# A change to a kernel

A Trainium2 kernel in raw Bass. Each change is traced through the code before it is run; then its result is given, and at the end why.

## The inputs

From the reference program:

~~~python
kernel_name = 'mk_conv_attn_hybrid_d2_conv_nhwc512_r4_e9dcb6'
~~~

The reference program's inputs, by name, type and shape:

~~~text
x: float32 [8, 48, 48, 128]
L0_conv_W_in: float32 [128, 512]
L0_conv_conv_k: float32 [3, 3, 1, 256]
L0_conv_W_xproj: float32 [256, 40]
L0_conv_W_dt: float32 [8, 256]
L0_conv_b_dt: float32 [256]
L0_conv_A_log: float32 [16]
L0_conv_Dskip: float32 [256]
L0_conv_W_dtN: float32 [256, 16]
L0_conv_b_dtN: float32 [16]
L0_conv_ln_g: float32 [256]
L0_conv_ln_b: float32 [256]
L0_conv_W_out: float32 [256, 128]
L0_conv_b_out: float32 [128]
L1_attn_norm_gamma: float32 [128]
L1_attn_w_qkv: float32 [384, 128]
L1_attn_w_out: float32 [128, 128]
L1_attn_out_gamma: float32 [128]
L1_ffn_Wg: float32 [128, 8]
L1_ffn_W1: float32 [8, 128, 384]
L1_ffn_W2: float32 [8, 384, 128]
L1_ffn_W3: float32 [8, 128, 384]
L1_ffn_b3: float32 [8, 384]
~~~

## The kernel

This version passes the check below. Parts that the changes do not touch are left out, as marked.

~~~python
from contextlib import ExitStack
import numpy as np
import concourse.bass as bass
from concourse import mybir
ALU = mybir.AluOpType
ACT = mybir.ActivationFunctionType
AX = mybir.AxisListType
# ... lines 8 to 13 stand in the diff
DI, NS, RK = 256, 16, 8
HV = DI // P
T = 384
ROWS = T // W
NC = L // T
TT = T // P
NT = L // P
JB = P // NS
NB = DI // JB
QD = 4
NH, DH = 8, 16
# ... lines 25 to 37 stand in the diff
    idx = np.arange(P)
    group = (idx[:, None] // 4 == idx[None, :] // 4).astype(np.float32) / 4
    heads = (idx[:, None] // DH == idx[None, :] // DH).astype(np.float32)
    mean = np.full((P, P), 1.0 / DI, np.float32)
# ... lines 42 to 50 stand in the diff
    with ExitStack() as ctx:
        def sb(name, shape, dt=F32):
            return ctx.enter_context(nc.sbuf_tensor(name, shape, dt))
# ... lines 54 to 60 stand in the diff
        w_z = sb("w_z", [P, DI])
        w_xp = sb("w_xp", [P, HV, RK + 2 * NS])
# ... lines 63 to 65 left out
        w_out = sb("w_out", [P, HV, D])
        b_out, ones = sb("b_out", [1, D]), sb("ones", [1, P])
        vecs = sb("vecs", [P, 16])
        w_qkv = sb("w_qkv", [P, 3 * D])
# ... lines 70 to 77 stand in the diff
        gx = sb("gx", [P, H + 2, W + 2])
        t1 = sb("t1", [P, NT, D])
        big_t = sb("big_t", [P, L])
        big_k = sb("big_k", [P, L])
        big_u = sb("big_u", [P, NT, D])
        qv = sb("qv", [P, 2, NT, D])
# ... lines 84 to 107 left out
        st = sb("st", [P, NT, 6])
        mv = sb("mv", [P, NT, 2])
        r1, r2, nb = (sb(n, [P, NT]) for n in ("r1", "r2", "nb"))
# ... lines 111 to 117 stand in the diff
        ps_dt, ps_x, ps_y, ps_conv = (psum(n) for n in ("ps_dt", "ps_x", "ps_y", "ps_conv"))
        ps_main, ps_h, ps_g, ps_sum = (psum(n) for n in ("ps_main", "ps_h", "ps_g", "ps_sum"))
        class Next:
            def __init__(self, j):
                self.j = j
        class Sem:
            def __init__(self, name, per, unit=1, first=0):
                self.sem = ctx.enter_context(nc.semaphore(name))
                self.per, self.unit, self.first = per, unit, first
            def at(self, i, k):
                if isinstance(i, Next):
                    return i.j * (self.per * self.unit) + (self.first + (self.per + k) * self.unit)
                return i * (self.per * self.unit) + (self.first + k * self.unit)
        banks = [ps_main, ps_h, ps_g, ps_sum]
        MAIN, HB, GB, SB = range(4)
# ... lines 133 to 135 left out
            scan_uses += [f"{name}{c + dc}" for name, n, dc in BESIDE if 0 <= c + dc < NC]
# ... lines 137 to 149 stand in the diff
            aux_of[name] = (b, aux_per[b])
            aux_per[b] += 1
        bank_names = ("main", "h", "g", "sum")
        aux_full = [Sem(f"{bank_names[b]}_full", aux_per[b]) for b in range(4)]
        aux_free = [Sem(f"{bank_names[b]}_free", aux_per[b], first=1) for b in range(4)]
        def aux(name):
            return banks[aux_of[name][0]]
        def free(i, name):
            b, k = aux_of[name]
            return aux_free[b].sem, aux_free[b].at(i, k)
        def full(i, name):
            b, k = aux_of[name]
            return aux_full[b].sem, aux_full[b].at(i, k + 1)
        def read(i, name):
            b, k = aux_of[name]
            return aux_free[b].sem, aux_free[b].at(i, k + 1)
        def fills(name):
            return aux_full[aux_of[name][0]].sem
        def frees(name):
            return aux_free[aux_of[name][0]].sem
# ... lines 170 to 176 left out
        SC = NB * NC
        s_const = Sem("s_const", 0)
        s_half = Sem("s_half", 0)
        s_clear, s_setup, s_rate = Sem("s_clear", 0), Sem("s_setup", 0), Sem("s_rate", 0)
# ... lines 181 to 189 left out
        s_dtread = Sem("s_dtread", SC, first=1)
        s_xrep = Sem("s_xrep", SC)
        s_xread = Sem("s_xread", SC, first=1)
# ... lines 193 to 202 left out
        s_xc = Sem("s_xc", 2 * NC, first=1)
        s_gn = Sem("s_gn", 2)
# ... lines 205 to 212 stand in the diff
        s_qexp = Sem("s_qexp", 1)
        s_q = Sem("s_q", 1)
        s_top, s_topexp = Sem("s_top", 1), Sem("s_topexp", 1)
        act_step, act_post = Sem("act_step", ACT_STEPS[0]), Sem("act_post", ACT_STEPS[1])
# ... lines 217 to 244 stand in the diff
                (state[:, 0:6, :].rearrange("p s t -> p (s t)"), a["conv_k"].broadcast_to([P, 9 * DI])),
                (w_xp[:, :, :], a["w_xp"].rearrange("(h p) n -> p h n", p=P)),
                (w_dtn[:, :, :], a["w_dtn"].rearrange("(h p) n -> p h n", p=P)),
                (w_dt[:, :], a["w_dt"]),
# ... lines 249 to 255 stand in the diff
            n_const = 16 * len(loads)
            def stack(i, c, k):
                s_full, dst_of = ((s_xstack, x_stack), (s_dtstack, dt_stack))[k]
                sp.wait_ge(s_lo.sem, s_lo.at(i, 2 * c + k + 1))
                for part in range(PARTS):
# ... lines 261 to 285 stand in the diff
            image(None, B - 1)
        @block.gpsimd
        def _(pool):
# ... lines 289 to 296 stand in the diff
                        k = NB * c + n
                        pool.wait_ge(s_state.sem, s_state.at(i, k + 1))
# ... lines 299 to 307 stand in the diff
            pe.wait_ge(s_clear.sem, N_CLEAR)
            pe.wait_ge(s_setup.sem, N_SETUP)
            def transposes(i, names, src):
                for g, name in enumerate(names):
                    pe.wait_ge(*free(i, name))
                    for k in range(TT):
                        ins = pe.transpose(aux(name)[:, P * k:P * k + P], src(TT * g + k), eye[:, :])
                    ins.then_inc(fills(name), 1)
# ... lines 316 to 318 left out
            def group_norm(i):
                for k, name in enumerate(("gm", "gv")):
                    pe.wait_ge(*free(i, name))
                    pe.wait_ge(s_gn.sem, s_gn.at(i, k + 1))
                    pe.matmul(aux(name)[:, 0:1], group[:, :], gmv[:, 2 * k:2 * k + 1], start=True, stop=True).then_inc(fills(name), 1)
            def halves(i, name, lhs, rhs, rows=P, inputs=()):
                pe.wait_ge(*free(i, name))
                for x in other_bank(name, *inputs):
                    pe.wait_ge(*read(i, x))
                for hf in range(HV):
                    ins = pe.matmul(aux(name)[0:rows, 0:T], lhs[:, hf, :], rhs[:, hf, :], start=hf == 0, stop=hf == HV - 1)
                ins.then_inc(fills(name), 1)
            def conv(i, c, hf, tap):
                if tap == 0:
                    pe.wait_ge(s_xc.sem, s_xc.at(i, 2 * c + hf))
# ... lines 334 to 398 left out
            def finish(i, c, name):
# ... lines 400 to 407 left out
                if name != "out":
                    src = y if name == "mean" else y_sq
# ... lines 410 to 443 left out
            def attend_context(i):
# ... lines 445 to 451 left out
                ins.then_inc(fills("ctx"), 1)
                pe.wait_ge(*free(i, "ctx2"))
                for x in other_bank("ctx2", "ctx"):
                    pe.wait_ge(*read(i, x))
                pe.matmul(aux("ctx2")[:, 0:D], ctx_t[:, :], w_proj[:, :], start=True, stop=True).then_inc(fills("ctx2"), 1)
            def attend_out(i):
                pe.wait_ge(s_q.sem, s_q.at(i, 1))
                transposes(i, [f"qT{g}" for g in range(NC)], lambda k: qv[:, 0, k, :])
                for g in range(NC):
                    name = f"ao{g}"
                    pe.wait_ge(*free(i, name))
                    for x in other_bank(name, "ctx2", f"qT{g}"):
                        pe.wait_ge(*read(i, x))
# ... lines 465 to 467 left out
                    ins.then_inc(fills(name), 1)
            def route(i):
                for g in range(NC):
                    name = f"uT{g}"
                    pe.wait_ge(s_xn.sem, s_xn.at(i, 2 * NC + g + 1))
                    pe.wait_ge(*free(i, name))
                    for k in range(TT):
                        ins = pe.transpose(aux(name)[:, P * k:P * k + P], big_u[:, TT * g + k, :], eye[:, :])
                    ins.then_inc(fills(name), 1)
                pe.wait_ge(*free(i, "logit"))
                for x in other_bank("logit", *(f"uT{g}" for g in range(NC))):
                    pe.wait_ge(*read(i, x))
# ... lines 480 to 503 stand in the diff
                    for tap in range(9):
                        conv(i, c, hf, tap)
            def first(i, lo, hi):
# ... lines 507 to 526 left out
            with pe.Fori(0, B - 1) as j:
# ... lines 528 to 533 left out
                first(i, 0, 6)
                attend_out(j)
                convs(i, 1)
# ... lines 537 to 560 stand in the diff
            act.wait_ge(s_rate.sem, 2)
# ... lines 562 to 566 left out
            def tie(j, ins):
                count[1] += 1
                ins.then_inc(act_post.sem, 1)
                act.wait_ge(act_post.sem, act_post.at(j, count[1]))
# ... lines 571 to 574 left out
            def evacuate(i, name, dst, src, func=ACT.Copy, **kw):
                act.wait_ge(*full(i, name))
                act.activation(dst, src, func, **kw).then_inc(frees(name), 1)
            roots = [0]
            def root(j, buf):
# ... lines 580 to 582 left out
                act.activation(buf, buf, ACT.Exp, scale=-0.5).then_inc(s_root.sem, 1)
            def load(i):
                logs()
                act.wait_ge(aux_free[MAIN].sem, aux_free[MAIN].at(i, 0))
                image = i.j + 1 if isinstance(i, Next) else i
                rows = a["x"][bass.ds(image, 1)].rearrange("o (k p) d -> p (o k) d", p=P)
# ... lines 589 to 595 stand in the diff
                    evacuate(i, f"xT{g}", gx[:, 1 + ROWS * g:1 + ROWS * g + ROWS, 1:1 + W],
                             aux(f"xT{g}")[:, 0:T].rearrange("p (r w) -> p r w", w=W))
            def group_norm(i):
                group_var = gmv[:, 5:6]
                act.wait_ge(*read(i, "gv"))
                link(i, act.activation(group_var, group_var, ACT.Ln))
                act.activation(group_var, group_var, ACT.Exp, scale=-0.5).then_inc(s_groot.sem, 1)
            def copy_conv(i, c, hf):
# ... lines 604 to 606 left out
                act.activation(xc[:, c % 3, hf, :], ps_conv[:, 0:T], ACT.Copy).then_inc(s_xc.sem, 1)
            def copy_C(i, c):
                if c >= 2:
                    act.wait_ge(s_prod.sem, s_prod.at(i, NB * (c - 1)))
                evacuate(i, f"C{c}", c_rep[:, c % 2, :], aux(f"C{c}")[:, 0:T])
            def copy_B(i, c):
                if c >= 1:
                    act.wait_ge(*read(i, f"dtN{c - 1}"))
# ... lines 615 to 621 left out
            def softplus(i, c, k):
                if k == 0:
                    act.wait_ge(*read(i, f"dt1{c}"))
# ... lines 625 to 634 left out
            def first_part(i, c, k):
# ... lines 636 to 642 left out
                src = dt if k else xc[:, c % 3]
# ... lines 644 to 684 left out
            def finish(i, c, n):
# ... lines 686 to 688 left out
                    inverse_root(i, c, n - 11)
# ... lines 690 to 701 stand in the diff
                    act.wait_ge(s_dtrep.sem, s_dtrep.at(i, k + 1))
                    if k >= 2:
                        act.wait_ge(s_state.sem, s_state.at(i, k - 1))
                    act.activation(decay[:, n % 2, :], ps_dt[:, 0:T], ACT.Exp, scale=decay_rate).then_inc(s_dtread.sem, 1)
# ... lines 706 to 719 left out
            def normalise(i, k, src, dst):
                act.wait_ge(s_coef.sem, s_coef.at(i, k + 1))
                for g in range(NC):
                    for t in range(TT * g, TT * g + TT):
                        ins = act.activation(dst[:, t, :], src[:, t, :], ACT.Identity, bias=nb[:, t:t + 1], scale=r1[:, t:t + 1])
                    ins.then_inc(s_xn.sem, 1)
# ... lines 726 to 729 left out
            def attend_project(i):
# ... lines 731 to 734 left out
                act.wait_ge(s_out.sem, s_out.at(i, 0))
# ... lines 736 to 738 left out
            def attend_context(i):
                for g in (NC - 3, NC - 2, NC - 1):
                    act.wait_ge(*read(i, f"kT{g}"))
                act.wait_ge(s_kmax.sem, s_kmax.at(i, 1))
                act.activation(big_k[:, :], big_k[:, :], ACT.Exp, bias=k_col[:, 0:1], accum_out=k_col[:, 1:2]).then_inc(s_kexp.sem, 1)
                act.wait_ge(s_qsub.sem, s_qsub.at(i, 1))
                act.activation(qv[:, 0], qv[:, 0], ACT.Exp).then_inc(s_qexp.sem, 1)
# ... lines 746 to 752 left out
            def attend_norm(i):
                root(i, r1[:, :])
                ao = big_k[:, :].rearrange("p (k d) -> p k d", d=D)
                normalise(i, 1, ao, ao)
            def route(i):
                root(i, r1[:, :])
                normalise(i, 2, acc, big_u)
                for g in range(NC):
# ... lines 761 to 766 stand in the diff
            def first(i, lo, hi):
# ... lines 768 to 786 left out
            with act.Fori(0, B - 1) as j:
# ... lines 788 to 796 left out
                first(i, 0, 6)
# ... lines 798 to 800 left out
                first(i, 6, 13)
# ... lines 802 to 810 stand in the diff
            count[:], roots[0] = (0, 0), 0
# ... lines 812 to 814 left out
            attend_context(j)
# ... lines 816 to 823 stand in the diff
        @block.vector
        def _(dve):
            dve.wait_ge(s_const.sem, n_const)
            for k, (dst, src) in enumerate(((w_b, w_xp[:, :, RK:RK + NS]), (w_c, w_xp[:, :, RK + NS:RK + 2 * NS]), (w_n, w_dtn[:, :, :]))):
                for hf in range(HV):
                    dve.tensor_copy(dst[:, hf, :].rearrange("p (n j) -> p n j", j=JB),
                                    src[:, hf, :].unsqueeze(2).broadcast_to([P, NS, JB])).then_inc(s_setup.sem, 1)
            taps = state[:, 0:6, :].rearrange("p s t -> p (s t)").rearrange("p (k d) -> p k d", d=DI)
            for tap in range(9):
                dve.tensor_tensor(w_conv[:, tap, :], y[:, 0, 0:DI], taps[:, tap, :], ALU.mult).then_inc(s_setup.sem, 1)
            dve.tensor_scalar(w_qkv[:, :], w_qkv[:, :], norm_gamma, None, ALU.mult).then_inc(s_setup.sem, 1)
            dve.tensor_copy(copy[:, :, :].rearrange("p (s b) m -> p s (b m)", s=2), prod[0:32 * PARTS, 0:2, 0:256]).then_inc(s_setup.sem, 1)
            dve.wait_ge(s_clear.sem, N_CLEAR)
            dve.wait_ge(s_setup.sem, N_SETUP)
            dve.tensor_scalar(vecs[:, 4:8], vecs[:, 4:8], 0.5, None, ALU.mult).then_inc(s_half.sem, 1)
# ... lines 839 to 843 left out
            def tie(j, ins):
                count[1] += 1
                ins.then_inc(dve_post.sem, 1)
                dve.wait_ge(dve_post.sem, dve_post.at(j, count[1]))
            def turn(i):
                for g in range(NC):
                    dve.wait_ge(*read(i, f"xT{g}"))
# ... lines 851 to 876 left out
            def project(i, c, n):
                if n in (2, 14):
                    k = 0 if n == 2 else 1
                    src = dt if k else xc[:, c % 3]
# ... lines 881 to 990 left out
            def attend_context(i):
# ... lines 992 to 1005 left out
                dve.tensor_tensor(q, q, q_max[:, :].unsqueeze(2).broadcast_to([P, NT * NH, DH]), ALU.mult).then_inc(s_q.sem, 1)
                dve.wait_ge(*full(i, "ctx"))
                dve.tensor_tensor(ctx_t[:, :], aux("ctx")[:, 0:D], heads[:, :], ALU.mult).then_inc(frees("ctx"), 1)
                dve.wait_ge(*full(i, "ctx2"))
                dve.tensor_scalar(ctx_o[:, :], aux("ctx2")[:, 0:D], k_col[:, 3:4], DH ** -0.5, ALU.mult, ALU.mult).then_inc(frees("ctx2"), 1)
            def attend_norm(i):
                for g in (NC - 3, NC - 2, NC - 1):
                    dve.wait_ge(*read(i, f"ao{g}"))
                ao = big_k[:, :].rearrange("p (k d) -> p k d", d=D)
                stats(i, 1, ao)
                dve.wait_ge(s_xn.sem, s_xn.at(i, 2 * NC))
                tie(i, dve.tensor_tensor(ao, ao, out_gamma[:, :].unsqueeze(1).broadcast_to([P, NT, D]), ALU.mult))
                tie(i, dve.tensor_tensor(acc, t1[:, :, :], ao, ALU.add))
            def route(i):
                stats(i, 2, acc)
                dve.wait_ge(*full(i, "logit"))
                dve.tensor_copy(logit[:, :, :].rearrange("p k e -> p (k e)"), aux("logit")[:, 0:NT * NE])
                for t in range(NT):
                    ins = dve.max(top[:, t, :], aux("logit")[:, NE * t:NE * t + NE])
                ins.then_inc(frees("logit"), 1)
                dve.wait_ge(*read(i, "logit"))
                dve.tensor_tensor(gw[:, 0, :], top[:, :, 1], top[:, :, 0], ALU.subtract).then_inc(s_top.sem, 1)
                for t in range(NT):
                    ins = dve.max_index(where[:, t, :], top[:, t, :], logit[:, t, :])
                tie(i, ins)
                tie(i, dve.tensor_copy(place[:, :, :], where[:, :, :]))
                dve.wait_ge(s_topexp.sem, s_topexp.at(i, 1))
                tie(i, dve.tensor_scalar(gw[:, 1, :], gw[:, 0, :], 1.0, None, ALU.add))
# ... lines 1034 to 1065 stand in the diff
            def scans(i, j):
                for c in range(NC):
                    scan(i, c, j)
                for n in range(NB):
# ... lines 1070 to 1075 left out
            with dve.Fori(0, B - 1) as j:
# ... lines 1077 to 1082 left out
                first(i, 0, 6)
                attend_norm(j)
# ... lines 1085 to 1092 stand in the diff
            count[:], roots[0] = (0, 0), 0
            attend_start(j)
# ... lines 1095 to 1104 stand in the diff
    from concourse import mybir as _mybir
    from concourse.bass_utils import run_bass_kernel_spmd as _run
    v = {k: _np.asarray(x) for k, x in v.items()}
    s, t, f = "L0_conv_", "L1_attn_", "L1_ffn_"
    halves = lambda x: x.reshape(HV, P).T
    states = lambda x: _np.repeat(x, JB).reshape(P, 1)
    arrays = {
        "x": v["x"].reshape(B, L, D), "w_in": v[s + "W_in"], "conv_k": v[s + "conv_k"].reshape(1, 9 * DI),
        "w_xp": v[s + "W_xproj"], "w_dt": v[s + "W_dt"], "w_dtn": v[s + "W_dtN"], "w_out": v[s + "W_out"],
        "b_out": v[s + "b_out"].reshape(1, D),
        "vecs": _np.concatenate([halves(v[s + "b_dt"]), halves(v[s + "Dskip"]), halves(v[s + "ln_g"]), halves(v[s + "ln_b"]),
# ... lines 1116 to 1123 stand in the diff
    given, aps = {}, {}
    for name in _ORDER:
        x = _np.ascontiguousarray(arrays[name])
# ... lines 1127 to 1132 left out
~~~

## The check

Each version is built for the chip and then run in the instruction-level simulator with its race detector on. The run must end, and the outputs must be finite and agree with the reference within bounds. A version can fail by a data race, a semaphore race, a deadlock, NaN or inf, wrong values, a read of memory that it has not written, or a refusal by the build. The simulator fills memory that was never written with NaN and refuses most reads of bytes that still belong to an earlier tile.

## Change 1, to the kernel above

~~~diff
--- before.py
+++ after.py
@@ -8,6 +8,7 @@
 F32 = mybir.dt.float32
 BF16 = mybir.dt.bfloat16
 U32 = mybir.dt.uint32
+I32 = mybir.dt.int32
 P = 128
 B, H, W, D = 8, 48, 48, 128
 L = H * W
@@ -25,13 +26,19 @@
 NE, F = 8, 384
 MF = F // P
 PARTS = 3
-N_CLEAR, N_SETUP = 3, 17
-ACT_STEPS, DVE_STEPS = (13,4), (63,45)
+N_CLEAR, N_SETUP = 4, 17
+ACT_STEPS, DVE_STEPS = (13,4), (63,59)
 BESIDE = (("dtr", 0, 1), ("dt0", 2, 1), ("dt1", 4, 1), ("mean", 7, -1), ("var", 10, -1), ("B", 12, 1), ("dtN", 14, 1),
           ("C", 16, 1), ("out", 18, -1), ("z0", 20, 1), ("z1", 24, 1))
 CONV_AT = (1, 12)
 FOLD_LAG = 3
-GROUP = 4
+TOP = 2
+NU = (TOP * L + NE * (P - 1)) // P
+NSC = TOP * NT
+TILE0, TILE_STEP, GATHER0 = NSC + 4, 3, 174
+GB_ROWS = 6
+UIN = 4
+WS = 3
 HS = 8
 def constants():
     eye = np.eye(P, dtype=np.float32)
@@ -42,9 +49,12 @@
     r = np.arange(32 * PARTS) % 32
     copy = np.stack([(r[:, None] == JB * b + idx[None, :] % JB) for b in range(4)], 1)
     fold = np.stack([(JB * b + idx[:, None] % JB == np.arange(32)[None, :]) for b in range(4)], 1)
-    iota = np.broadcast_to(np.arange(NE, dtype=np.float32), (P, NE))
+    iota = np.broadcast_to(np.arange(NU, dtype=np.float32), (P, NU))
+    before = (idx[:, None] < idx[None, :]).astype(np.float32)
+    running = np.broadcast_to(np.tile((np.arange(NT) > 0).astype(np.float32), NE), (P, NE * NT))
     return {
-        "eye": eye, "group": group, "heads": heads, "mean": mean, "iota": np.ascontiguousarray(iota),
+        "eye": eye, "group": group, "heads": heads, "mean": mean, "iota": np.ascontiguousarray(iota), "before": before,
+        "full": np.ones((P, P), np.float32), "running": np.ascontiguousarray(running),
         "copy": np.ascontiguousarray(copy.astype(np.float32)), "fold": np.ascontiguousarray(fold.astype(np.float32)),
     }
 def build(nc, a):
@@ -54,7 +64,8 @@
         def psum(name):
             return ctx.enter_context(nc.psum_tensor(name, [P, 512], F32))
         eye, group, heads, mean = (sb(n, [P, P]) for n in ("eye", "group", "heads", "mean"))
-        iota = sb("iota", [P, NE])
+        before, full_ones = sb("before", [P, P]), sb("full_ones", [P, P])
+        iota, running = sb("iota", [P, NU]), sb("running", [P, NE, NT])
         fold = sb("fold", [P, 4, 32])
         copy = sb("copy", [32 * PARTS, 4, P], BF16)
         w_conv = sb("w_conv", [P, 9, DI])
@@ -70,8 +81,7 @@
         w_proj = sb("w_proj", [P, D])
         out_gamma = sb("out_gamma", [P, D])
         w_gate = sb("w_gate", [P, NE])
-        b3 = sb("b3", [P, NE, MF])
-        w1, w3, w2 = (sb(n, [P, 2, F]) for n in ("w1", "w3", "w2"))
+        w_exp = sb("w_exp", [P, WS, 3 * F + MF])
         b_dt, d_skip, ln_g, ln_b = (vecs[:, 2 * k:2 * k + 2] for k in range(4))
         b_dtn, decay_rate, eps_ln, norm_gamma = (vecs[:, k:k + 1] for k in (8, 9, 10, 11))
         x_tok = sb("x_tok", [P, NT, D])
@@ -111,7 +121,13 @@
         q_max, q_sum = sb("q_max", [P, NT * NH]), sb("q_sum", [P, NT * NH])
         k_col = sb("k_col", [P, 4])
         ctx_t, ctx_o = sb("ctx_t", [P, D]), sb("ctx_o", [P, D])
-        logit, top, gate, pick = (sb(n, [P, NT, NE]) for n in ("logit", "top", "gate", "pick"))
+        logit, top = (sb(n, [P, NT, NE]) for n in ("logit", "top"))
+        each = [big_k[:, NE * NT * k:NE * NT * (k + 1)].rearrange("p (e t) -> p e t", e=NE) for k in range(7)]
+        chosen, (both_of, upto, earlier, rank, picked) = each[0:TOP], each[TOP:]
+        tally = sb("tally", [P, 4, NE])
+        owner = big_k[:, NE * NT * 7:NE * NT * 7 + NU * NE].rearrange("p (u e) -> p u e", e=NE)
+        tile_expert, expert_of = sb("tile_expert", [P, NU]), sb("expert_of", [P, NU], I32)
+        pos, row_of = sb("pos", [P, TOP, NT]), sb("row_of", [P, NSC], I32)
         where = sb("where", [P, NT, NE], U32)
         place = sb("place", [P, NT, NE])
         gw = sb("gw", [P, 4, NT])
@@ -137,13 +153,12 @@
         scan_uses += [f"{name}{NC - 1}" for name, n, dc in BESIDE if dc == -1]
         attn_uses = [f"xnT{g}" for g in range(NC)] + [f"kT{g}" for g in range(NC)] + [f"qv{g}" for g in range(NT // 2)]
         attn_uses += [f"ek{g}" for g in range(NC)] + ["ctx", "ctx2"] + [f"qT{g}" for g in range(NC)]
-        attn_uses += [f"ao{g}" for g in range(NC)] + [f"uT{g}" for g in range(NC)] + ["logit"]
-        MO = NE * NC * MF
+        attn_uses += [f"ao{g}" for g in range(NC)] + [f"uT{g}" for g in range(NC)] + ["logit", "rank"]
         placed = [(name, MAIN) for name in scan_uses]
         placed += [(name, (HB, GB, SB)[n % 3]) for n, name in enumerate(attn_uses)]
-        for u in range(MO):
-            placed += [(f"h{u}", HB), (f"g{u}", GB)]
-        placed += [(f"moe{g}", SB) for g in range(NE * NC)]
+        placed += [("T0", HB)]
+        for u in range(NU):
+            placed += [(f"h{u}", HB), (f"g{u}", GB), (f"moe{u}", SB)] + [(f"T{u + 1}", HB)] * (u + 1 < NU)
         aux_of = {}
         aux_per = [0] * 4
         for name, b in placed:
@@ -205,8 +220,15 @@
         s_var = Sem("s_var", 4)
         s_root = Sem("s_root", 4)
         s_groot = Sem("s_groot", 1)
-        s_htanh = Sem("s_htanh", MO)
-        s_gated = Sem("s_gated", MO)
+        s_htanh = Sem("s_htanh", NU)
+        s_sorted = Sem("s_sorted", 2)
+        s_init = Sem("s_init", 0)
+        s_scatter = Sem("s_scatter", NSC, 16)
+        in_slot = [(NU + UIN - 1 - b) // UIN for b in range(UIN)]
+        s_uload = [Sem(f"s_uload{b}", in_slot[b], 16) for b in range(UIN)]
+        s_ostore = [Sem(f"s_ostore{b}", in_slot[b], 16) for b in range(UIN)]
+        s_gather = [Sem(f"s_gather{b}", GB_ROWS, 16) for b in range(NSC // GB_ROWS)]
+        s_added = Sem("s_added", 1, first=1)
         s_coef = Sem("s_coef", 3)
         s_xn = Sem("s_xn", 3 * NC)
         s_qsub = Sem("s_qsub", 1)
@@ -217,28 +239,31 @@
         dve_step, dve_post = Sem("dve_step", DVE_STEPS[0]), Sem("dve_post", DVE_STEPS[1])
         s_kmax = Sem("s_kmax", 1)
         s_kexp = Sem("s_kexp", 1)
-        s_w = [Sem(f"s_w{b}", NE // 2, 48) for b in range(2)]
+        s_w = [Sem(f"s_w{b}", (NU + WS - 1 - b) // WS, 16) for b in range(WS)]
         s_out = Sem("s_out", 1, 16, first=16)
         acc = qv[:, 0]
-        hidden = qv[:, 1].rearrange("p k d -> p (k d)").rearrange("p (s t) -> p s t", t=T)
-        silu = big_k[:, :].rearrange("p (s t) -> p s t", t=T)
-        HID = L // T
-        SLOTS = SC + GROUP + 1
-        assert GROUP * NE * NC == SC
-        def unit_at(k):
-            return MF * (k // GROUP) + k % GROUP if k < SC and k % GROUP < MF else None
-        def sums_at(k):
-            return k // GROUP - 1 if k % GROUP == GROUP - 1 and k >= GROUP else None
-        def add_at(k):
-            return k // GROUP - 2 if k % GROUP == 0 and k >= 2 * GROUP else None
+        qv_rest = qv[:, 1].rearrange("p k d -> p (k d)").rearrange("p (s t) -> p s t", t=F)
+        HID = 4
+        hidden, silu = qv_rest[:, 0:HID], qv_rest[:, HID:HID + 2]
+        tiles = big_t[:, :].rearrange("p (s d) -> p s d", d=D)
+        u_in, u_t, u_out = tiles[:, 0:UIN], tiles[:, UIN:UIN + 3], tiles[:, UIN + 3:2 * UIN + 3]
+        gathered = (big_u[:, :, :], big_k[:, :].rearrange("p (k d) -> p k d", d=D))
+        rows_in = nc.dram_tensor("rows_in", [NU * P, D], F32, kind="Internal").ap()
+        rows_out = nc.dram_tensor("rows_out", [NU * P, D], F32, kind="Internal").ap()
+        def tile_at(k, shift):
+            u, r = divmod(k - TILE0 - shift, TILE_STEP)
+            return u if r == 0 and 0 <= u < NU else None
+        assert TILE0 + TILE_STEP * NU + 4 <= GATHER0 <= SC
         block = ctx.enter_context(nc.Block())
         n_const = 0
+        N_INIT = 16 * -(-NU // NT)
         @block.sync
         def _(sp):
             nonlocal n_const
             loads = [
                 (eye[:, :], a["eye"]), (group[:, :], a["group"]), (heads[:, :], a["heads"]), (mean[:, :], a["mean"]),
-                (iota[:, :], a["iota"]), (fold[:, :, :], a["fold"]),
+                (iota[:, :], a["iota"]), (before[:, :], a["before"]), (full_ones[:, :], a["full"]),
+                (running[:, :, :], a["running"].rearrange("p (e t) -> p e t", e=NE)), (fold[:, :, :], a["fold"]),
                 (prod[0:32 * PARTS, 0:2, 0:256].rearrange("p s t -> p s t"),
                  a["copy"].rearrange("p (s b) m -> p s (b m)", s=2)),
                 (y[:, 0, 0:DI], a["w_in"][:, 0:DI]), (w_z[:, :], a["w_in"][:, DI:2 * DI]),
@@ -249,7 +274,7 @@
                 (w_out[:, :, :], a["w_out"].rearrange("(h p) n -> p h n", p=P)),
                 (b_out[:, :], a["b_out"]), (vecs[:, 0:10], a["vecs"]), (vecs[:, 11:12], a["norm_gamma"]),
                 (w_qkv[:, :], a["w_qkv"]), (w_proj[:, :], a["w_proj"]), (out_gamma[:, :], a["out_gamma"].broadcast_to([P, D])),
-                (w_gate[:, :], a["w_gate"]), (b3[:, :, :], a["b3"]),
+                (w_gate[:, :], a["w_gate"]),
             ]
             for dst, src in loads:
                 sp.dma_start(dst, src).then_inc(s_const.sem, 16)
@@ -261,25 +286,33 @@
                     for q in range(QD):
                         dst = dst_of[32 * part:32 * part + 32, c % 2].rearrange("p (h q) t -> p h q t", q=QD)[:, :, q, :]
                         sp.dma_start(dst, parts[32 * q:32 * q + 32, part]).then_inc(s_full.sem, 16)
-            def weights(j, e):
-                if e < 2:
-                    sp.wait_ge(aux_free[SB].sem, aux_free[SB].at(j, 0))
-                else:
-                    sp.wait_ge(*read(j, f"moe{NC * (e - 1) - 1}"))
-                for dst, src in ((w1, a["w1"]), (w3, a["w3"])):
-                    sp.dma_start(dst[:, e % 2, :], src[e]).then_inc(s_w[e % 2].sem, 16)
-                sp.dma_start(w2[:, e % 2, :].rearrange("p (m d) -> p m d", m=MF),
-                             a["w2"][e].rearrange("(m p) d -> p m d", p=P)).then_inc(s_w[e % 2].sem, 16)
+            def load_tile(j, u):
+                if u == 0:
+                    sp.wait_ge(s_scatter.sem, s_scatter.at(j, NSC))
+                if u >= UIN:
+                    sp.wait_ge(*full(j, f"T{u - UIN}"))
+                sp.dma_start(u_in[:, u % UIN, :], rows_in[P * u:P * u + P, :]).then_inc(s_uload[u % UIN].sem, 16)
+            def store_tile(j, u):
+                if u == 0:
+                    sp.wait_ge(s_added.sem, s_added.at(j, 0))
+                sp.wait_ge(*read(j, f"moe{u}"))
+                sp.dma_start(rows_out[P * u:P * u + P, :], u_out[:, u % UIN, :]).then_inc(s_ostore[u % UIN].sem, 16)
             def image(i, j):
                 for k in range(-NB, SC):
                     c, n = k // NB + 1, k % NB
-                    if j is not None and k == -NB:
-                        weights(j, 0)
-                        weights(j, 1)
                     if i is not None and c < NC and n in (6, 17):
                         stack(i, c, 0 if n == 6 else 1)
-                    if j is not None and k >= SC // NE and k % (SC // NE) == 6 and k // (SC // NE) + 1 < NE:
-                        weights(j, k // (SC // NE) + 1)
+                    if j is not None:
+                        if tile_at(k, -4) is not None:
+                            load_tile(j, tile_at(k, -4))
+                        if tile_at(k, 4) is not None:
+                            store_tile(j, tile_at(k, 4))
+            sp.wait_ge(s_clear.sem, N_CLEAR)
+            zeros = rows_in.rearrange("(k p) d -> p k d", p=P)
+            for k in range(0, NU, NT):
+                n = min(NT, NU - k)
+                sp.dma_start(zeros[:, k:k + n, :], big_u[:, 0:n, :]).then_inc(s_init.sem, 16)
+            sp.wait_ge(s_init.sem, N_INIT)
             image(0, None)
             with sp.Fori(0, B - 1) as j:
                 image(Next(j), j)
@@ -289,8 +322,27 @@
             pool.memset(gx[:, :, :], 0.0).then_inc(s_clear.sem, 1)
             pool.memset(ones[:, :], 1.0).then_inc(s_clear.sem, 1)
             pool.memset(eps_ln, 1e-5).then_inc(s_clear.sem, 1)
+            pool.memset(big_u[:, :, :], 0.0).then_inc(s_clear.sem, 1)
             pool.wait_ge(s_clear.sem, N_CLEAR)
-            def products(i):
+            pool.wait_ge(s_init.sem, N_INIT)
+            def scatter(j, g):
+                if g == 0:
+                    pool.wait_ge(s_xn.sem, s_xn.at(j, 3 * NC))
+                    pool.wait_ge(s_sorted.sem, s_sorted.at(j, 2))
+                pool.indirect_dma_start(rows_in, bass.IndirectOffsetOnAxis(ap=row_of[:, g:g + 1], axis=0),
+                                        big_u[:, g % NT, :], None).then_inc(s_scatter.sem, 16)
+            def gather(j, g):
+                if g == 0:
+                    for b in range(UIN):
+                        pool.wait_ge(s_ostore[b].sem, s_ostore[b].at(j, in_slot[b]))
+                pool.indirect_dma_start(gathered[g // NT][:, g % NT, :], None, rows_out,
+                                        bass.IndirectOffsetOnAxis(ap=row_of[:, g:g + 1], axis=0)).then_inc(s_gather[g // GB_ROWS].sem, 16)
+            def experts(j, k):
+                if k < NSC:
+                    scatter(j, k)
+                if 0 <= k - GATHER0 < NSC:
+                    gather(j, k - GATHER0)
+            def products(i, j):
                 for c in range(NC):
                     pool.wait_ge(*read(i, f"C{c}"))
                     for n in range(NB):
@@ -299,9 +351,15 @@
                         if k >= HS:
                             pool.wait_ge(s_fold.sem, s_fold.at(i, (k - HS) // QD + 1))
                         pool.tensor_tensor(prod[:, n % HS, :], state[:, n % HS, :], c_rep[:, c % 2, :], ALU.mult).then_inc(s_prod.sem, 1)
-            products(0)
+                        if j is not None:
+                            experts(j, k)
+            products(0, None)
             with pool.Fori(0, B - 1) as j:
-                products(Next(j))
+                products(Next(j), j)
+                for k in range(SC, GATHER0 + NSC):
+                    experts(j, k)
+            for k in range(GATHER0 + NSC):
+                experts(B - 1, k)
         @block.tensor
         def _(pe):
             pe.wait_ge(s_const.sem, n_const)
@@ -480,24 +538,38 @@
                 for k in range(NT):
                     ins = pe.matmul(aux("logit")[:, NE * k:NE * k + NE], big_t[:, P * k:P * k + P], w_gate[:, :], start=True, stop=True)
                 ins.then_inc(fills("logit"), 1)
+            def sort(i):
+                pe.wait_ge(s_sorted.sem, s_sorted.at(i, 1))
+                pe.wait_ge(*free(i, "rank"))
+                o = aux("rank")[:, 0:NE * NT]
+                pe.matmul(o, before[:, :], both_of[:, :, :], start=True, stop=False)
+                pe.matmul(o, full_ones[:, :], earlier[:, :, :], start=False, stop=True)
+                pe.matmul(aux("rank")[:, NE * NT:NE * NT + NE], full_ones[:, :], upto[:, :, NT - 1],
+                          start=True, stop=True).then_inc(fills("rank"), 1)
             def experts(j, k):
-                u, s = unit_at(k), sums_at(k)
+                u = tile_at(k, 0)
                 if u is not None:
-                    e, g, m = u // (NC * MF), u // MF % NC, u % MF
-                    if u % (NC * MF) == 0:
-                        pe.wait_ge(s_w[e % 2].sem, s_w[e % 2].at(j, e // 2 + 1))
-                    for name, w in ((f"h{u}", w1), (f"g{u}", w3)):
+                    pe.wait_ge(*read(j, f"T{u}"))
+                    pe.wait_ge(s_w[u % WS].sem, s_w[u % WS].at(j, u // WS + 1))
+                    for name, o in ((f"h{u}", 0), (f"g{u}", F)):
                         pe.wait_ge(*free(j, name))
-                        pe.matmul(aux(name)[:, 0:T], w[:, e % 2, P * m:P * m + P], big_t[:, T * g:T * g + T],
-                                  start=True, stop=True).then_inc(fills(name), 1)
-                if s is not None:
-                    e, name = s // NC, f"moe{s}"
+                        for m in range(MF):
+                            ins = pe.matmul(aux(name)[:, P * m:P * m + P], w_exp[:, u % WS, o + P * m:o + P * m + P],
+                                            u_t[:, u % 3, :], start=True, stop=True)
+                        ins.then_inc(fills(name), 1)
+                u = tile_at(k, -2)
+                if u is not None:
+                    pe.wait_ge(s_uload[u % UIN].sem, s_uload[u % UIN].at(j, u // UIN + 1))
+                    pe.wait_ge(*free(j, f"T{u}"))
+                    pe.transpose(aux(f"T{u}")[:, 0:P], u_in[:, u % UIN, :], eye[:, :]).then_inc(fills(f"T{u}"), 1)
+                u = tile_at(k, 2)
+                if u is not None:
+                    name = f"moe{u}"
                     pe.wait_ge(*free(j, name))
-                    pe.wait_ge(*read(j, f"g{MF * s + MF - 1}"))
-                    for t in range(TT):
-                        for m in range(MF):
-                            ins = pe.matmul(aux(name)[:, P * t:P * t + P], hidden[:, (MF * s + m) % HID, P * t:P * t + P],
-                                            w2[:, e % 2, P * m:P * m + P], start=m == 0, stop=m == MF - 1)
+                    pe.wait_ge(*read(j, f"g{u}"))
+                    for m in range(MF):
+                        ins = pe.matmul(aux(name)[:, 0:P], hidden[:, u % HID, P * m:P * m + P],
+                                        w_exp[:, u % WS, 2 * F + P * m:2 * F + P * m + P], start=m == 0, stop=m == MF - 1)
                     ins.then_inc(fills(name), 1)
             def convs(i, c):
                 for hf in range(HV):
@@ -537,24 +609,25 @@
                 first(i, 6, 13)
                 route(j)
                 first(i, 13, NB)
+                sort(j)
                 scans(i, j)
-                for k in range(SC, SLOTS):
-                    experts(j, k)
             j = B - 1
             attend_project(j)
             attend_context(j)
             attend_out(j)
             route(j)
-            for k in range(SLOTS):
+            sort(j)
+            for k in range(SC):
                 experts(j, k)
         @block.scalar
         def _(act):
-            for s in (*aux_free, s_dtread, s_xread, s_xc, s_out):
+            for s in (s_added, *aux_free, s_dtread, s_xread, s_xc, s_out):
                 act.sem_inc(s.sem, s.first)
             act.wait_ge(s_const.sem, n_const)
             act.wait_ge(s_clear.sem, N_CLEAR)
             act.wait_ge(s_setup.sem, N_SETUP)
             act.wait_ge(s_half.sem, 1)
+            act.wait_ge(s_init.sem, N_INIT)
             act.activation(y_rs[:, 0:1], decay_rate, ACT.Exp).then_inc(s_rate.sem, 1)
             act.wait_ge(s_rate.sem, 1)
             act.activation(decay_rate, y_rs[:, 0:1], ACT.Copy, scale=-1.0).then_inc(s_rate.sem, 1)
@@ -589,7 +662,7 @@
                 for c in range(NC):
                     act.dma_start(x_tok[:, TT * c:TT * c + TT, :], rows[:, TT * c:TT * c + TT, :]).then_inc(s_x.sem, 16)
             def store(j):
-                act.wait_ge(aux_free[SB].sem, aux_free[SB].at(j, aux_per[SB]))
+                act.wait_ge(s_added.sem, s_added.at(j, 1))
                 act.dma_start(a["out"][bass.ds(j, 1)].rearrange("o (k p) d -> p (o k) d", p=P), acc).then_inc(s_out.sem, 16)
             def turn(i):
                 for g in range(NC):
@@ -690,12 +763,28 @@
                 if n == 14:
                     affine(i, c)
             def experts(j, k):
-                u = unit_at(k)
+                u = tile_at(k, -5)
                 if u is not None:
+                    e = act.value_load(expert_of[0:1, u:u + 1], min_val=0, max_val=NE - 1)
+                    if u < WS:
+                        act.wait_ge(aux_free[SB].sem, aux_free[SB].at(j, 0))
+                    else:
+                        act.wait_ge(*full(j, f"moe{u - WS}"))
+                    act.dma_start(w_exp[:, u % WS, :], a["w_exp"][bass.ds(e, 1)].rearrange("o p f -> p (o f)")).then_inc(s_w[u % WS].sem, 16)
+                u = tile_at(k, 0)
+                if u is not None:
+                    act.wait_ge(*full(j, f"h{u}"))
                     if u >= 2:
                         act.wait_ge(*read(j, f"g{u - 2}"))
-                    act.wait_ge(*full(j, f"h{u}"))
-                    act.activation(silu[:, u % 2, :], aux(f"h{u}")[:, 0:T], ACT.Tanh, scale=0.5).then_inc(s_htanh.sem, 1)
+                    act.activation(silu[:, u % 2, :], aux(f"h{u}")[:, 0:F], ACT.Tanh, scale=0.5).then_inc(s_htanh.sem, 1)
+                u = tile_at(k, -1)
+                if u is not None:
+                    evacuate(j, f"T{u}", u_t[:, u % 3, :], aux(f"T{u}")[:, 0:P])
+                u = tile_at(k, 3)
+                if u is not None:
+                    if u >= UIN:
+                        act.wait_ge(s_ostore[u % UIN].sem, s_ostore[u % UIN].at(j, u // UIN))
+                    evacuate(j, f"moe{u}", u_out[:, u % UIN, :], aux(f"moe{u}")[:, 0:P])
             def scan(i, c, j):
                 for n in range(NB):
                     k = NB * c + n
@@ -761,6 +850,8 @@
                     evacuate(i, f"uT{g}", big_t[:, T * g:T * g + T], aux(f"uT{g}")[:, 0:T])
                 act.wait_ge(s_top.sem, s_top.at(i, 1))
                 act.activation(gw[:, 0, :], gw[:, 0, :], ACT.Exp).then_inc(s_topexp.sem, 1)
+            def sort(i):
+                act.wait_ge(s_sorted.sem, s_sorted.at(i, 2))
             def convs(i, c):
                 for hf in range(HV):
                     copy_conv(i, c, hf)
@@ -802,9 +893,8 @@
                 route(j)
                 tanhs()
                 first(i, 13, NB)
+                sort(j)
                 scans(i, j)
-                for k in range(SC, SLOTS):
-                    experts(j, k)
                 store(j)
             assert count == [ACT_STEPS[0], ACT_STEPS[1]], count
             j = B - 1
@@ -816,8 +906,9 @@
             attend_out(j)
             attend_norm(j)
             route(j)
+            sort(j)
             tanhs()
-            for k in range(SLOTS):
+            for k in range(SC):
                 experts(j, k)
             store(j)
             act.wait_ge(s_out.sem, 16 * (B + 1))
@@ -1034,32 +1125,62 @@
                 tie(i, dve.reciprocal(gw[:, 2, :], gw[:, 1, :]))
                 tie(i, dve.tensor_scalar(gw[:, 2, :], gw[:, 2, :], 0.5, None, ALU.mult))
                 tie(i, dve.tensor_tensor(gw[:, 3, :], gw[:, 2, :], gw[:, 0, :], ALU.mult))
-                for k, dst in enumerate((gate, pick)):
-                    tie(i, dve.tensor_tensor(dst[:, :, :], place[:, :, k:k + 1].broadcast_to([P, NT, NE]),
-                                              iota[:, :].unsqueeze(1).broadcast_to([P, NT, NE]), ALU.is_equal))
-                    tie(i, dve.tensor_tensor(dst[:, :, :], dst[:, :, :], gw[:, 2 + k, :].unsqueeze(2).broadcast_to([P, NT, NE]), ALU.mult))
-                tie(i, dve.tensor_tensor(gate[:, :, :], gate[:, :, :], pick[:, :, :], ALU.add))
+                for k in range(TOP):
+                    ins = dve.tensor_tensor(chosen[k], place[:, :, k].unsqueeze(1).broadcast_to([P, NE, NT]),
+                                            iota[:, 0:NE].unsqueeze(2).broadcast_to([P, NE, NT]), ALU.is_equal)
+                    tie(i, ins)
+                tie(i, dve.tensor_tensor(both_of[:, :, :], chosen[0], chosen[1], ALU.add))
+                flat = lambda v: v[:, :, :].rearrange("p e t -> p (e t)")
+                tie(i, dve.tensor_tensor_scan(flat(upto), flat(running), flat(both_of), 0.0, ALU.mult, ALU.add))
+                dve.tensor_tensor(earlier[:, :, :], upto[:, :, :], both_of[:, :, :], ALU.subtract).then_inc(s_sorted.sem, 1)
+            def sort(i):
+                dve.wait_ge(*full(i, "rank"))
+                tie(i, dve.tensor_copy(tally[:, 0, :], aux("rank")[:, NE * NT:NE * NT + NE]))
+                tie(i, dve.tensor_scalar(tally[:, 3, :], tally[:, 0, :], 1.0 / P, None, ALU.mult))
+                tie(i, dve.tensor_tensor(picked[:, :, :], tally[:, 3, :].unsqueeze(2).broadcast_to([P, NE, NT]),
+                                         iota[:, 0:NT].unsqueeze(1).broadcast_to([P, NE, NT]), ALU.is_gt))
+                tie(i, dve.tensor_reduce(tally[:, 1, :], picked[:, :, :], AX.X, ALU.add))
+                tie(i, dve.tensor_tensor_scan(tally[:, 2, :], full_ones[:, 0:NE], tally[:, 1, :], 0.0, ALU.mult, ALU.add))
+                tie(i, dve.tensor_tensor(tally[:, 3, :], tally[:, 2, :], tally[:, 1, :], ALU.subtract))
+                tie(i, dve.tensor_scalar(tally[:, 3, :], tally[:, 3, :], float(P), None, ALU.mult))
+                dve.tensor_tensor(rank[:, :, :], aux("rank")[:, 0:NE * NT].rearrange("p (e t) -> p e t", e=NE),
+                                  tally[:, 3, :].unsqueeze(2).broadcast_to([P, NE, NT]), ALU.add).then_inc(frees("rank"), 1)
+                dve.wait_ge(*read(i, "rank"))
+                for k in range(TOP):
+                    tie(i, dve.tensor_tensor(picked[:, :, :], chosen[k], rank[:, :, :], ALU.mult))
+                    tie(i, dve.tensor_reduce(pos[:, k, :], picked[:, :, :].rearrange("p e t -> p t e"), AX.X, ALU.add))
+                tie(i, dve.tensor_copy(row_of[:, :], pos[:, :, :].rearrange("p k t -> p (k t)")))
+                tie(i, dve.tensor_tensor(owner[:, :, :], iota[:, :].unsqueeze(2).broadcast_to([P, NU, NE]),
+                                         tally[:, 2, :].unsqueeze(1).broadcast_to([P, NU, NE]), ALU.is_ge))
+                tie(i, dve.tensor_reduce(tile_expert[:, :], owner[:, :, :], AX.X, ALU.add))
+                dve.tensor_scalar(expert_of[:, :], tile_expert[:, :], float(NE - 1), None, ALU.min).then_inc(s_sorted.sem, 1)
             def experts(j, k):
-                u, s = unit_at(k), add_at(k)
+                u = tile_at(k, 0)
                 if u is not None:
-                    e, m = u // (NC * MF), u % MF
                     dve.wait_ge(s_htanh.sem, s_htanh.at(j, u + 1))
-                    dve.scalar_tensor_tensor(out=silu[:, u % 2, :], in0=silu[:, u % 2, :], scalar=1.0, in1=aux(f"h{u}")[:, 0:T],
+                    dve.scalar_tensor_tensor(out=silu[:, u % 2, :], in0=silu[:, u % 2, :], scalar=1.0, in1=aux(f"h{u}")[:, 0:F],
                                              op0=ALU.add, op1=ALU.mult).then_inc(frees(f"h{u}"), 1)
                     dve.wait_ge(*full(j, f"g{u}"))
                     dve.wait_ge(*read(j, f"h{u}"))
                     if u >= HID:
-                        dve.wait_ge(*full(j, f"moe{u // MF - HID // MF}"))
-                    dve.scalar_tensor_tensor(out=hidden[:, u % HID, :], in0=aux(f"g{u}")[:, 0:T], scalar=b3[:, e, m:m + 1],
-                                             in1=silu[:, u % 2, :], op0=ALU.add, op1=ALU.mult).then_inc(frees(f"g{u}"), 1)
-                if s is not None:
-                    e, g, name = s // NC, s % NC, f"moe{s}"
-                    dve.wait_ge(*full(j, name))
-                    for n in range(TT):
-                        t = TT * g + n
-                        ins = dve.scalar_tensor_tensor(out=acc[:, t, :], in0=aux(name)[:, P * n:P * n + P], scalar=gate[:, t, e:e + 1],
-                                                       in1=acc[:, t, :], op0=ALU.mult, op1=ALU.add)
-                    ins.then_inc(frees(name), 1)
+                        dve.wait_ge(*full(j, f"moe{u - HID}"))
+                    for m in range(MF):
+                        o = slice(P * m, P * m + P)
+                        ins = dve.scalar_tensor_tensor(out=hidden[:, u % HID, o], in0=aux(f"g{u}")[:, o],
+                                                       scalar=w_exp[:, u % WS, 3 * F + m:3 * F + m + 1],
+                                                       in1=silu[:, u % 2, o], op0=ALU.add, op1=ALU.mult)
+                    ins.then_inc(frees(f"g{u}"), 1)
+                g = k - GATHER0 - GB_ROWS - 1
+                if 0 <= g < NSC:
+                    n, t = g // NT, g % NT
+                    if g % GB_ROWS == 0:
+                        dve.wait_ge(s_gather[g // GB_ROWS].sem, s_gather[g // GB_ROWS].at(j, GB_ROWS))
+                    ins = dve.scalar_tensor_tensor(out=acc[:, t, :], in0=gathered[n][:, t, :], scalar=gw[:, 2 + n, t:t + 1],
+                                                   in1=acc[:, t, :], op0=ALU.mult, op1=ALU.add)
+                    if g == NT - 1:
+                        tie(j, ins)
+                    if g == NSC - 1:
+                        ins.then_inc(s_added.sem, 1)
             def first(i, lo, hi):
                 for n in range(lo, hi):
                     project(i, 0, n)
@@ -1085,8 +1206,9 @@
                 first(i, 6, 13)
                 route(j)
                 first(i, 13, NB)
+                sort(j)
                 scans(i, j)
-                for k in range(SC, SLOTS):
+                for k in range(SC, GATHER0 + NSC + GB_ROWS + 1):
                     experts(j, k)
             assert count == [DVE_STEPS[0], DVE_STEPS[1]], count
             j = B - 1
@@ -1095,10 +1217,11 @@
             attend_context(j)
             attend_norm(j)
             route(j)
-            for k in range(SLOTS):
+            sort(j)
+            for k in range(GATHER0 + NSC + GB_ROWS + 1):
                 experts(j, k)
 _ORDER = ["x", "w_in", "conv_k", "w_xp", "w_dt", "w_dtn", "w_out", "b_out", "vecs", "norm_gamma", "w_qkv", "w_proj",
-          "out_gamma", "w_gate", "w1", "w2", "w3", "b3", "eye", "group", "heads", "mean", "iota", "copy", "fold"]
+          "out_gamma", "w_gate", "w_exp", "before", "full", "running", "eye", "group", "heads", "mean", "iota", "copy", "fold"]
 def kernel(**v):
     import numpy as _np
     import concourse.bacc as _bacc
@@ -1116,8 +1239,8 @@
                                  states(v[s + "b_dtN"]), states(v[s + "A_log"])], axis=1),
         "norm_gamma": v[t + "norm_gamma"].reshape(P, 1), "w_qkv": v[t + "w_qkv"].T, "w_proj": v[t + "w_out"].T,
         "out_gamma": v[t + "out_gamma"].reshape(1, D), "w_gate": v[f + "Wg"],
-        "w1": v[f + "W1"], "w2": v[f + "W2"], "w3": v[f + "W3"],
-        "b3": v[f + "b3"].reshape(NE, MF, P).transpose(2, 0, 1),
+        "w_exp": _np.concatenate([v[f + "W1"], v[f + "W3"], v[f + "W2"].reshape(NE, MF, P, D).transpose(0, 2, 1, 3).reshape(NE, P, F),
+                                  v[f + "b3"].reshape(NE, MF, P).transpose(0, 2, 1)], axis=2),
         **constants(),
     }
     nc = _bacc.Bacc("TRN2", target_bir_lowering=False, num_devices=1, dynamic_dma_scratch_size=4096)
~~~

### Trace

1. The hunks, in order.
 - Constants: N_CLEAR 3→4, DVE post steps 45→59. NU = (4608+1016)//128 = 43, NSC = 36, TILE0 = 40, step 3, GATHER0 = 174. New constants `before`, `full`, `running`; wider `iota`.
 - Buffers: `w_exp` [P,3,1155] replaces w1/w3/w2/b3; gate and pick go. Sort scratch lives in `big_k`; new `tally`, `pos`, `row_of`, `expert_of`.
 - Banks: "rank" joins attn_uses; T/h in HB, g in GB, moe in SB.
 - Semaphores: s_sorted, s_init, s_scatter, s_uload, s_ostore, s_gather, s_added; s_w reshaped.
 - Views: tiles in `big_t`, hidden and silu in `qv[:,1]`, gathers into `big_u` and `big_k`. DRAM `rows_in`, `rows_out`.
 - SP: zero fill, tile loads and stores. Pool: scatters and gathers. PE: sort and tiles. ACT: weight loads by register, evacuations. DVE: sort, gating, final add. Host: `w_exp` packing.

2. Counts. Can 43 tiles be exceeded? The sum of ceil(n_e/128) is at most floor((4608+8·127)/128) = 43. in_slot is 11,11,11,10 = 43, s_w is 15,14,14 = 43, and s_gather is six semaphores of 6. The assert reads 40+129+4 = 173 ≤ 174 ≤ 192. N_INIT = 16·3 = 48, matching chunks of 18, 18 and 7. N_CLEAR gains the `big_u` memset.

3. DVE post steps. Removed ties: 2·2+1 = 5. Added: in route 2+1+1 = 4, in sort 7+4+3 = 14, in experts 1 (`if g == NT - 1`). 45−5+19 = 59, which is the constant.

4. Space in views. `big_k` holds 2304: seven pieces of 144 make 1008, and owner adds 344 to 1352. `qv[:,1]` is 2304 = 6·384, four hidden and two silu. `big_t` has 18 tiles and uses 4+3+4 = 11. Net SBUF growth is about 16360−10464 = 5.9 KB per partition. The total cannot be formed because allocations are left out.

5. Sort arithmetic. The scan with `running` zero at t=0 gives a per-expert inclusive count over t, and `earlier` is exclusive. `before[k,m]=1` for k<m, so `before.T @ both_of` counts lower partitions and `full_ones @ earlier` counts earlier columns: a unique rank. Tiles per expert come from n/128 > 0..17, which is ceil up to 18, enough for n=2304. `tally[:,2]` is the inclusive end; `owner` counts ends ≤ u, giving the expert, clamped to 7. Column g = k·18+t agrees with `big_u[:, g % NT]` and `gw[:, 2 + n, t]`. Each DVE read-after-write here passes through tie or through a semaphore wait.

6. The rank bank. Two accumulating matmuls write columns 0:144, then a third with start=True writes 144:152. Does it damage the first group? The Trainium skill's PSUM page says the start flag clears bits over the bank, not data; the first group is finished, so its sums stay. The moving operand is 3-D against a 2-D output of the same 144 elements; the printed lines show no rule against it.

7. Bank order in HB is T0,h0,T1,h1,…. PE issues T{u} at k=38+3u and h{u} at 40+3u: T0 38, h0 40, T1 41, h1 43, …, T42 164, h42 166. The orders agree. moe{u} at 42+3u ends at 168. ACT evacuates T at 39+3u, moe at 43+3u.

8. Slot reuse. `u_in`: load u waits `full(T{u-4})`. `u_t` slot u%3: T{u+3} is evacuated at k=48+3u; tanh u+2 at 46+3u has waited `read(g{u})`, and DVE waited `full(g{u})` before it, so both matmuls have read the tile. `hidden` waits `full(moe{u-4})`; silu waits `read(g{u-2})`. `u_out` waits s_ostore at u//4. `w_exp` slot: ACT waits `full(moe{u-3})`, whose matmul waited `read(g{u-3})`; this also covers DVE's bias read. DVE does not wait s_w itself, but `full(g{u})` follows PE's s_w wait.

9. Weight selection. `value_load(expert_of[0:1, u:u+1])` at k=35+3u follows ACT's `s_sorted.at(i, 2)`. The host block is W1|W3|W2|b3 = 384·3+3 = 1155 columns. W2 is laid out by chunk m on partitions, and b3 is (NE,P,MF); both fit the slices. The omitted 0.5 of silu is still in gw[:,2], and gw[:,3] derives from it.

10. DRAM order. Zero fill: SP waits s_clear, and Pool and ACT wait s_init 48 before scatters or new `big_u` writes. Do scatters overlap one another? Rows are unique by step 5, so the bytes are disjoint; how the detector treats dynamic rows is not shown. Load u=0 waits all 36·16 of s_scatter. Gathers wait all four s_ostore counts. Next image: scatter follows the whole chain of the old loads; `store_tile` u=0 waits `s_added.at(j,0)` = j+1, met by the initial increment for j=0 and by DVE's last add afterwards. Padding rows hold zeros or older finite rows and their results are never gathered.

11. DMA counting. The Trainium skill's DMA page warns that two DMAs in flight on one semaphore can satisfy a partial wait. s_scatter is awaited only at its image total; each s_gather group of six only at 96(j+1); in s_uload, s_ostore and s_w the next DMA of a slot is held until the earlier one was consumed. No partial wait remains.

12. Deadlock by lag. SP load 0 at k=36 needs Pool k=35, which needs stacks issued by SP at k=6 and 17. SP store u at 44+3u needs ACT 43+3u; the last pair is 170 and 169. Pool's first gather comes at 174 after its product, and everything it needs lies at 170 or below. DVE add g=0 at k=181 needs Pool 179; g=6 at 187 needs 185. The last gather is at k=209, and DVE's range to 216 gives g=35. The scan bodies are partly left out, so exact placement is not visible; the margins are two steps on Pool and more on SP's stacks.

13. Reuse across images. ACT's store waits `s_added.at(j, 1)` before the next attention touches `big_k`, `big_u`, `big_t`. DVE's own adds precede its next work. The acc second pass at g=18 follows the tie at g=17. A gather into `big_u` overwrites scatter sources only after s_ostore, which descends from the s_scatter wait. The gather into `big_k` comes after PE's rank matmuls and DVE's owner reduce by the same chain.

14. Weighing. No printed line yields a fault. The riskiest new access is the 36 unordered scatters into `rows_in`, closed by unique ranks and SP's `s_scatter.at(j, NSC)` wait; after it come SBUF growth and builder treatment of the indirect DMAs and register loads. The forecast is that the version passes.

Verdict before the run: it passes the check (chance of passing: 75 in 100).

### Result

The version passed the check.

## Why change 1 passed

A near version failed with a semaphore race:

~~~text
SemaphoreRace: SP (I-325) increments semaphore 147:s_uload from 32 to 48 and is not ordered after PE (I-5378)'s wait for it >= 32, which can be met by SP (I-309) (incremented it to 32) and also by this update: on hardware the wait may pass after either.
~~~

From that version to this one (the hunks that bear on the fault; 4 others are left out):

~~~diff
--- before.py
+++ after.py
@@ -37,4 +37,6 @@
 NSC = TOP * NT
 TILE0, TILE_STEP, GATHER0 = NSC + 4, 3, 174
+GB_ROWS = 6
+UIN = 4
 WS = 3
 HS = 8
@@ -223,7 +225,8 @@
         s_init = Sem("s_init", 0)
         s_scatter = Sem("s_scatter", NSC, 16)
-        s_uload = Sem("s_uload", NU, 16, first=16)
-        s_ostore = Sem("s_ostore", NU, 16)
-        s_gather = Sem("s_gather", NSC, 16)
+        in_slot = [(NU + UIN - 1 - b) // UIN for b in range(UIN)]
+        s_uload = [Sem(f"s_uload{b}", in_slot[b], 16) for b in range(UIN)]
+        s_ostore = [Sem(f"s_ostore{b}", in_slot[b], 16) for b in range(UIN)]
+        s_gather = [Sem(f"s_gather{b}", GB_ROWS, 16) for b in range(NSC // GB_ROWS)]
         s_added = Sem("s_added", 1, first=1)
         s_coef = Sem("s_coef", 3)
@@ -290,10 +292,10 @@
                 if u >= UIN:
                     sp.wait_ge(*full(j, f"T{u - UIN}"))
-                sp.dma_start(u_in[:, u % UIN, :], rows_in[P * u:P * u + P, :]).then_inc(s_uload.sem, 16)
+                sp.dma_start(u_in[:, u % UIN, :], rows_in[P * u:P * u + P, :]).then_inc(s_uload[u % UIN].sem, 16)
             def store_tile(j, u):
                 if u == 0:
                     sp.wait_ge(s_added.sem, s_added.at(j, 0))
                 sp.wait_ge(*read(j, f"moe{u}"))
-                sp.dma_start(rows_out[P * u:P * u + P, :], u_out[:, u % UIN, :]).then_inc(s_ostore.sem, 16)
+                sp.dma_start(rows_out[P * u:P * u + P, :], u_out[:, u % UIN, :]).then_inc(s_ostore[u % UIN].sem, 16)
             def image(i, j):
                 for k in range(-NB, SC):
@@ -328,12 +330,12 @@
                     pool.wait_ge(s_xn.sem, s_xn.at(j, 3 * NC))
                     pool.wait_ge(s_sorted.sem, s_sorted.at(j, 2))
-                    pool.wait_ge(s_uload.sem, s_uload.at(j, 0))
                 pool.indirect_dma_start(rows_in, bass.IndirectOffsetOnAxis(ap=row_of[:, g:g + 1], axis=0),
                                         big_u[:, g % NT, :], None).then_inc(s_scatter.sem, 16)
             def gather(j, g):
                 if g == 0:
-                    pool.wait_ge(s_ostore.sem, s_ostore.at(j, NU))
+                    for b in range(UIN):
+                        pool.wait_ge(s_ostore[b].sem, s_ostore[b].at(j, in_slot[b]))
                 pool.indirect_dma_start(gathered[g // NT][:, g % NT, :], None, rows_out,
-                                        bass.IndirectOffsetOnAxis(ap=row_of[:, g:g + 1], axis=0)).then_inc(s_gather.sem, 16)
+                                        bass.IndirectOffsetOnAxis(ap=row_of[:, g:g + 1], axis=0)).then_inc(s_gather[g // GB_ROWS].sem, 16)
             def experts(j, k):
                 if k < NSC:
@@ -558,5 +560,5 @@
                 u = tile_at(k, -2)
                 if u is not None:
-                    pe.wait_ge(s_uload.sem, s_uload.at(j, u + 1))
+                    pe.wait_ge(s_uload[u % UIN].sem, s_uload[u % UIN].at(j, u // UIN + 1))
                     pe.wait_ge(*free(j, f"T{u}"))
                     pe.transpose(aux(f"T{u}")[:, 0:P], u_in[:, u % UIN, :], eye[:, :]).then_inc(fills(f"T{u}"), 1)
@@ -620,5 +622,5 @@
         @block.scalar
         def _(act):
-            for s in (s_uload, s_added, *aux_free, s_dtread, s_xread, s_xc, s_out):
+            for s in (s_added, *aux_free, s_dtread, s_xread, s_xc, s_out):
                 act.sem_inc(s.sem, s.first)
             act.wait_ge(s_const.sem, n_const)
@@ -782,5 +784,5 @@
                 if u is not None:
                     if u >= UIN:
-                        act.wait_ge(s_ostore.sem, s_ostore.at(j, u - UIN + 1))
+                        act.wait_ge(s_ostore[u % UIN].sem, s_ostore[u % UIN].at(j, u // UIN))
                     evacuate(j, f"moe{u}", u_out[:, u % UIN, :], aux(f"moe{u}")[:, 0:P])
             def scan(i, c, j):
@@ -1169,10 +1171,13 @@
                                                        in1=silu[:, u % 2, o], op0=ALU.add, op1=ALU.mult)
                     ins.then_inc(frees(f"g{u}"), 1)
-                g = k - GATHER0 - 2
+                g = k - GATHER0 - GB_ROWS - 1
                 if 0 <= g < NSC:
                     n, t = g // NT, g % NT
-                    dve.wait_ge(s_gather.sem, s_gather.at(j, g + 1))
+                    if g % GB_ROWS == 0:
+                        dve.wait_ge(s_gather[g // GB_ROWS].sem, s_gather[g // GB_ROWS].at(j, GB_ROWS))
                     ins = dve.scalar_tensor_tensor(out=acc[:, t, :], in0=gathered[n][:, t, :], scalar=gw[:, 2 + n, t:t + 1],
                                                    in1=acc[:, t, :], op0=ALU.mult, op1=ALU.add)
+                    if g == NT - 1:
+                        tie(j, ins)
                     if g == NSC - 1:
                         ins.then_inc(s_added.sem, 1)
~~~

The weak point is the tile-load pipeline, because SP keeps more than one `rows_in` load in flight. In the near version all of them raised one `s_uload`, and PE waited `s_uload.at(j, u + 1)`. With `first=16`, the first tile of the first image needs 32. The message shows I-309 raising the count to 32 and I-325 raising it to 48, unordered with PE's wait for 32. These are likely the loads of tiles 0 and 1: `if u >= UIN` holds back no load before tile 4.

The message supplies the rule: another increment that can meet a wait must be ordered after it, or after the increments that the wait counts. The Trainium skill's DMA page gives the chip's reason: sixteen engines finish independently, so a later DMA's increments can fill an earlier count; it asks for one semaphore per in-flight slot.

The passing version has `s_uload[u % UIN]`. A slot's next load in the image waits `full(j, f"T{u - UIN}")`, raised by the transpose that follows PE's wait, so within an image one load per slot is outstanding.

`s_ostore` is split likewise: store u follows ACT's evacuation, which already waited for store u-4. `s_gather` has one semaphore per six gathers, awaited only at 96(j+1). The near version's shared `s_ostore` and `s_gather` waits likely had the same fault (not run).

The trace in hindsight. The forecast was right. Step 11 decided it: it asked whether two DMAs in flight could satisfy a partial wait, and found slots held back or waits taken at totals. Step 8's `full(T{u-4})` wait is the supporting line.

Step 4's space total and step 12's scan placement rested on left-out lines; so, in part, did step 13's order across images. Step 6's rank operand shape and step 10's unordered scatters by dynamic rows were left to the builder and the detector. For this build and simulator run the result settles those doubts; the chip was not run.

To carry over. When a change streams DMAs through a ring of buffers, check each intermediate semaphore wait: the next DMA on that semaphore must be held until after that wait or until the DMAs that it counts have completed, or the wait must be for the total of all DMAs in flight.
